# A change to a kernel

A Trainium2 kernel in Tile. Each change is traced through the code before it is run; then its result is given, and at the end why.

## The inputs

The reference program's inputs, by name, type and shape:

~~~text
x: float32 [64, 256, 320]
ctx_2048: float32 [64, 77, 512]
fside_S_0: float32 [256]
L0_xattn_Wq: float32 [320, 320]
L0_xattn_Wk: float32 [320, 512]
L0_xattn_Wv: float32 [320, 512]
L0_xattn_Wk_ip: float32 [320, 512]
L0_xattn_Wv_ip: float32 [320, 512]
L0_xattn_Wo: float32 [320, 320]
L0_xattn_bo: float32 [320]
L1_xattn_W_q: float32 [320, 320]
L1_xattn_W_k: float32 [512, 320]
L1_xattn_W_v: float32 [512, 320]
L1_xattn_W_k_ip: float32 [512, 320]
L1_xattn_W_v_ip: float32 [512, 320]
L1_xattn_W_out: float32 [320, 320]
L1_xattn_b_out: float32 [320]
~~~

## The kernel

This version passes the check below. Parts that the changes do not touch are left out, as marked.

~~~python
from contextlib import ExitStack
import concourse.bass as bass
import concourse.tile as tile
from concourse import mybir
from concourse.masks import make_identity
from concourse._compat import with_exitstack
F32 = mybir.dt.float32
AF = mybir.ActivationFunctionType
ALU = mybir.AluOpType
AX = mybir.AxisListType
PSUM = bass.MemoryType.PSUM
H = 20
D = 16
C = 320
E = 512
S = 256
T = 77
NIP = 4
TT = T - NIP
P = 128
KE = E // P
# ... lines 22 to 28 stand in the diff
R0, R1 = T - M, TT - M
QR = 32
SLOTS = H + 4
UNITS = ((0, 0), (0, 1), (1, 0), (1, 1), (2, 0))
PLACES = (0, 24, 8, 32, 16)
HT = H - 4
NU = 2 * len(UNITS)
LAG = NU + 3
SCALE = D**-0.5
SEM = 0.5
EPS = 1e-12
def keep_order(tc, first):
    before = {}
    kept = {mybir.EngineType.PE, mybir.EngineType.Activation, mybir.EngineType.DVE, mybir.EngineType.Pool}
    for n, ins in enumerate(list(tc.nc.cur_bb.bb.instructions)):
        if ins.engine not in kept and not (ins.engine == mybir.EngineType.SP and n < first):
            continue
# ... lines 46 to 51 left out
        before[ins.engine] = ins
@with_exitstack
def tile_two_cross_attentions(ctx: ExitStack, tc: tile.TileContext, a: dict, out: bass.AP):
    nc = tc.nc
    x_in, c_in, cip_in = a["x"], a["ctx"], a["ctx_ip"]
    NB = x_in.shape[1] // S
    NP = NB // 2
    S2 = 2 * S
    const = ctx.enter_context(tc.tile_pool(name="const", bufs=1))
    big = ctx.enter_context(tc.tile_pool(name="big", bufs=2))
    sp = ctx.enter_context(tc.tile_pool(name="sp", bufs=2))
    small = ctx.enter_context(tc.tile_pool(name="small", bufs=4))
    psc = ctx.enter_context(tc.tile_pool(name="psc", bufs=1, space=PSUM))
    dram = ctx.enter_context(tc.tile_pool(name="dram", bufs=1, space=bass.MemoryType.DRAM))
    ptr = ctx.enter_context(tc.tile_pool(name="ptr", bufs=2, space=PSUM))
    pms = ctx.enter_context(tc.tile_pool(name="pms", bufs=2, space=PSUM))
    def load_chan(name, queue):
        w = const.tile([P, 4, C], F32, tag=name, name=name)
        nc.vector.memset(w[HALF:, 2, :], 0.0)
        nc.vector.memset(w[:HALF, 3, :], 0.0)
        queue.dma_start(w[:, :2, :], a[name][: 2 * P, :].rearrange("(i p) c -> p i c", p=P))
        for b in range(2):
# ... lines 74 to 85 stand in the diff
        queue.dma_start(w, a[name].rearrange("(k p) c -> p k c", p=P))
        return w
    def load_bias(name, queue):
        w = const.tile([P, 3], F32, tag=name, name=name)
        queue.dma_start(w[:, :2], a[name][: 2 * P, :].rearrange("(i p) o -> p (i o)", p=P))
        for b in range(2):
            queue.dma_start(w[b * HALF : (b + 1) * HALF, 2:], a[name][2 * P :, :])
        return w
    cts, xts = {}, {}
    def load_context(p):
        ct = cts[p] = big.tile([P, KE, 2, T], F32, tag="ct", name=f"ct{p}")
        nc.sync.dma_start(
# ... lines 98 to 106 stand in the diff
            queue.dma_start(last[b * HALF : (b + 1) * HALF, :], x_in[2 * P :, t0 + b * S : t0 + (b + 1) * S])
    wv, wq, wo, bo = [None] * 2, [None] * 2, [None] * 2, [None] * 2
    cfs = {}
    def load_rows(i):
        r0 = i * P
        n = min(P, NB * T - r0)
        cf = cfs[i] = sp.tile([P, KE, P], F32, tag="cf", name=f"cf{i}")
        nc.sync.dma_start(cf[:, :, :n], c_in[:, r0 : r0 + n].rearrange("(k p) t -> p k t", p=P))
    def key_columns(l, c0, c1):
        return a[f"wk{l}"].rearrange("(k p) c -> p k c", p=P)[:, :, c0:c1]
    wk = [const.tile([P, KE, 2 * P], F32, tag=f"wk{l}", name=f"wk{l}") for l in range(2)]
    wk_last = const.tile([P, KE, P], F32, tag="wk_last", name="wk_last")
    nc.sync.dma_start(wk[0][:, :, :P], key_columns(0, 0, P))
    load_context(0)
    nc.sync.dma_start(wk[0][:, :, P:], key_columns(0, P, 2 * P))
    for l in range(2):
        nc.sync.dma_start(wk_last[:, :, l * HALF : (l + 1) * HALF], key_columns(l, 2 * P, C))
    wq[0] = load_chan("wq0", nc.scalar)
    load_x(0, nc.scalar)
    load_rows(0)
    wv[0], wv[1] = load_ctx_weight("wv0", nc.sync), load_ctx_weight("wv1", nc.sync)
    load_rows(1)
# ... lines 129 to 136 stand in the diff
        if g == 1:
            queue.dma_start(cip, cip_in.rearrange("(k p) t -> p k t", p=P))
            load_ctx_weight("wkip1", queue, wkip)
        elif g == 3:
            load_ctx_weight("wvip1", queue, wvip)
        elif g == 5:
            wo[0], bo[0] = load_out("wo0", queue), load_bias("bo0", queue)
        elif g == 6:
            wq[1] = load_chan("wq1", queue)
        elif g == 8:
            wo[1], bo[1] = load_out("wo1", queue), load_bias("bo1", queue)
            queue.dma_start(smask, a["smask"])
    ident = const.tile([P, P], F32, tag="ident", name="ident")
    make_identity(nc, ident)
    ones = const.tile([P, P], F32, tag="ones", name="ones")
    nc.vector.memset(ones, 1.0)
    def blocks(name, rows, n, width):
        m = const.tile([P, n], F32, tag=name, name=name)
        nc.gpsimd.memset(m, 1.0)
        nc.gpsimd.affine_select(
            out=m[:rows], in_=m[:rows], pattern=[[-width, n]], compare_op=ALU.is_ge,
            fill=0.0, base=0, channel_multiplier=1,
        )
        nc.gpsimd.affine_select(
            out=m[:rows], in_=m[:rows], pattern=[[width, n]], compare_op=ALU.is_ge,
# ... lines 162 to 164 left out
    head_mask = blocks("head_mask", P, 8, D)
    for n in (4, 2):
        nc.gpsimd.tensor_add(head_mask[:, :n], head_mask[:, :n], head_mask[:, n : 2 * n])
    ip_mask = blocks("ip_mask", H * NIP, H, NIP)
    half = blocks("half", P, 2, M)
    rest0 = blocks("rest0", 8 * R0, 8, R0)
    rest1 = const.tile([P, 4, 2], F32, tag="rest1", name="rest1")
    nc.gpsimd.memset(rest1, 1.0)
    for sign in (1, -1):
        nc.gpsimd.affine_select(
            out=rest1, in_=rest1, pattern=[[-sign * QR, 4], [-sign * R1, 2]], compare_op=ALU.is_ge,
            fill=0.0, base=0 if sign > 0 else R1 - 1, channel_multiplier=sign,
# ... lines 177 to 180 left out
    gv = [const.tile([P, 3, 4, GV], F32, tag=f"gv{b}", name=f"gv{b}") for b in range(2)]
    gr = [const.tile([P, 3, 2, GR], F32, tag=f"gr{b}", name=f"gr{b}") for b in range(2)]
# ... lines 183 to 188 left out
    v_rest = [const.tile([P, C], F32, tag=f"v_rest{b}", name=f"v_rest{b}") for b in range(2)]
    g_rest = [const.tile([P, R0], F32, tag=f"g_rest{b}", name=f"g_rest{b}") for b in range(2)]
    for t in (*v_rest, *g_rest):
        nc.vector.memset(t, 0.0)
    parts1 = [const.tile([P, 5, 2, M], F32, tag=f"parts1{i}", name=f"parts1{i}") for i in range(3)]
    for t in parts1:
        nc.vector.memset(t[:, 4], 0.0)
    vip_rows = dram.tile([NIP * NB, C], F32, tag="vip_rows", name="vip_rows")
    v_rows = {}
    kipT = const.tile([P, 3, NIP * NB], F32, tag="kipT", name="kipT")
    rip = const.tile([P, NIP * NB], F32, tag="rip", name="rip")
    def image_keys(i):
        ps = pms.tile([P, 512], F32, tag="ms", name=f"kip_ps{i}")
        for k in range(KE):
            for r0, r1 in ((0, P),) if i < 2 else ((0, HALF), (HALF, P)):
                nc.tensor.matmul(
                    ps[r0:r1, : NIP * NB], wkip[:, k, i * P : min((i + 1) * P, C)], cip[:, k, :],
                    start=(k == 0), stop=(k == KE - 1),
                )
        nc.scalar.copy(kipT[:, i, :], ps[:, : NIP * NB])
    def image_rows():
        for r0 in range(0, NIP * NB, P):
            n = min(P, NIP * NB - r0)
            ps = pms.tile([P, 512], F32, tag="ms", name=f"vip_ps{r0}")
            for k in range(KE):
                nc.tensor.matmul(
                    ps[:n, :C], cip[:, k, r0 : r0 + n], wvip[:, k, :], start=(k == 0), stop=(k == KE - 1)
                )
            rows = small.tile([P, C], F32, tag="vm", name=f"vip_rows{r0}", bufs=1)
            nc.scalar.copy(rows[:n], ps[:n, :C])
            nc.sync.dma_start(vip_rows[r0 : r0 + n, :], rows[:n])
    def image_norms():
        sq = wkip.rearrange("p k c -> p (k c)")[:, : KE * NIP * NB].rearrange("p (k t) -> p k t", k=KE)
        nc.vector.tensor_mul(sq, cip, cip)
        ps = pms.tile([P, 512], F32, tag="ms", name="ss_ps")
        for k in range(KE):
            nc.tensor.matmul(ps[:, : NIP * NB], ones, sq[:, k, :], start=(k == 0), stop=(k == KE - 1))
        nc.vector.tensor_scalar_max(rip, ps[:, : NIP * NB], EPS * EPS)
        nc.scalar.activation(rip, rip, AF.Sqrt)
        nc.vector.reciprocal(rip, rip)
    kTs, kbds, qs, vips, aTs = {}, {}, {}, {}, {}
    def keys(l, p, i):
        nt = (T, TT)[l]
        if i == 0:
            kTs[l] = big.tile([P, 2, 2, T], F32, tag=f"kT{l}", name=f"kT{l}_{p}", bufs=1)
        ps = pms.tile([P, 512], F32, tag="ms", name=f"k_ps{l}_{p}_{i}")
        pv = ps[:, : 2 * nt].rearrange("p (b t) -> p b t", b=2)
        for k in range(KE):
            nc.tensor.matmul(
                pv, wk[l][:, k, i * P : (i + 1) * P], cts[p][:, k, :, :nt], start=(k == 0), stop=(k == KE - 1)
            )
        nc.scalar.copy(kTs[l][:, i, :, :nt], pv)
    def last_keys(p):
        ps = pms.tile([P, 512], F32, tag="ms", name=f"kl_ps{p}")
        pv = ps[:, : 2 * T].rearrange("p (b t) -> p b t", b=2)
        for k in range(KE):
            nc.tensor.matmul(pv, wk_last[:, k, :], cts[p][:, k], start=(k == 0), stop=(k == KE - 1))
        for l in range(2):
            nt = (T, TT)[l]
# ... lines 248 to 256 left out
    def keys_by_head(l, p, b):
# ... lines 258 to 265 left out
    def value_rows(i, l):
        n = min(P, NB * T - i * P)
        if l == 0:
            stage[i] = sp.tile([P, 2, C], F32, tag="vs", name=f"vs{i}", bufs=1)
        ps = pms.tile([P, 512], F32, tag="ms", name=f"v_ps{l}_{i}")
        for k in range(KE):
            nc.tensor.matmul(ps[:n, :C], cfs[i][:, k, :n], wv[l][:, k, :], start=(k == 0), stop=(k == KE - 1))
        nc.scalar.copy(stage[i][:n, l, :], ps[:n, :C])
        if l:
            v_rows[i] = dram.tile([P, 2, C], F32, tag="v_rows", name=f"v_rows{i}", bufs=8)
            nc.sync.dma_start(v_rows[i][:n], stage[i][:n])
            if (i + 2) * P < NB * T:
                load_rows(i + 2)
    def from_rows(to, l, p, b, t0, t1):
        r0 = (2 * p + b) * T
        at, end = r0 + t0, r0 + t1
        while at < end:
            i, r = divmod(at, P)
            n = min(P - r, end - at)
            o = at - r0 - t0
            nc.sync.dma_start(to[o : o + n, :], v_rows[i][r : r + n, l, :])
            at += n
    v0s = {}
    fetched = {}
    def values(l, p, b):
        nt = (T, TT)[l]
        rem = nt - M
        vm = small.tile([P, C], F32, tag="vm", name=f"vm{l}_{p}_{b}", bufs=1)
        vr = v_rest[b] if l else small.tile([8 * rem, C], F32, tag="vr", name=f"vr{p}_{b}", bufs=1)
        for e in range(2):
            from_rows(vm[e * M : (e + 1) * M, :], l, p, b, 0, M)
        for i in range(8):
            r = i // 2 * QR + i % 2 * rem if l else i * rem
            from_rows(vr[r : r + rem, :], l, p, b, M, nt)
        fetched[l] = (vm, vr)
    def place_values(l, p, b):
        rem = (T, TT)[l] - M
        vm, vr = fetched[l]
        if l:
            for j in range(2):
                rows = slice(j * M, (j + 1) * M)
                for part in range(2):
                    nc.gpsimd.tensor_copy(
                        gv[b][rows, part, :, T : T + D].rearrange("p (e a) d -> p e a d", e=2),
                        vm[rows, 8 * D * part : 8 * D * (part + 1)].rearrange(
# ... lines 311 to 313 left out
                nc.gpsimd.tensor_copy(
                    gv[b][rows, 2, :, T : T + D].rearrange("p (e a) d -> p e a d", e=2),
                    vm[rows, HT * D + j * QR : HT * D + (j + 1) * QR]
                    .rearrange("p (e d) -> p e d", e=2).unsqueeze(2).broadcast_to([M, 2, 2, D]),
                )
            for r in range(4):
                rows = slice(r * QR, (r + 1) * QR)
                full = [QR, 2, 2, D]
                nc.gpsimd.tensor_tensor(
                    gr[b][rows, :2, :, T - M : T - M + D],
                    vr[rows, : HT * D].rearrange("p (i r e d) -> p r i e d", i=2, r=4, e=2)[:, r],
                    rest1[rows].unsqueeze(1).unsqueeze(3).broadcast_to(full), ALU.mult,
                )
                c0 = HT * D + r % 2 * QR
                nc.gpsimd.tensor_tensor(
                    gr[b][rows, 2, :, T - M : T - M + D], vr[rows, c0 : c0 + QR].rearrange("p (e d) -> p e d", e=2),
                    rest1[rows].unsqueeze(2).broadcast_to([QR, 2, D]), ALU.mult,
                )
            return
        v0, vr0 = v0s[b] = (
            small.tile([P, H // 2, 2, D], F32, tag="v0", name=f"v0_{p}_{b}", bufs=2),
            small.tile([8 * rem, SLOTS, D], F32, tag="vr0", name=f"vr0_{p}_{b}", bufs=2),
        )
        nc.gpsimd.tensor_tensor(
            v0, vm.rearrange("p (j e d) -> p j e d", e=2, d=D),
            half.unsqueeze(1).unsqueeze(3).broadcast_to([P, H // 2, 2, D]), ALU.mult,
        )
        n = 8 * rem
        v = vr[:n].rearrange("p (h d) -> p h d", d=D)
        nc.gpsimd.tensor_tensor(
            vr0[:, :16].rearrange("p (i g) d -> p i g d", g=8),
            v[:, :16].rearrange("p (i g) d -> p i g d", g=8),
            rest0[:n].unsqueeze(1).unsqueeze(3).broadcast_to([n, 2, 8, D]), ALU.mult,
        )
        nc.gpsimd.tensor_tensor(
            vr0[:, 16:].rearrange("p (i g) d -> p i g d", g=4),
            v[:, 16:].unsqueeze(1).broadcast_to([n, 2, 4, D]),
            rest0[:n].rearrange("p (i g) -> p i g", g=4).unsqueeze(3).broadcast_to([n, 2, 4, D]), ALU.mult,
        )
    def image_values(p, b):
        n, r0 = H * NIP, (2 * p + b) * NIP
        vip = vips[p, b] = big.tile([n, C], F32, tag="vip", name=f"vip{p}_{b}", bufs=3)
        for h in range(H):
            nc.sync.dma_start(vip[h * NIP : (h + 1) * NIP, :], vip_rows[r0 : r0 + NIP, :])
    def place_image_values(p, b):
        n, vip = H * NIP, vips[p, b]
        v = vip.rearrange("p (h d) -> p h d", d=D)
        nc.gpsimd.tensor_tensor(v, v, ip_mask[:n].unsqueeze(2).broadcast_to([n, H, D]), ALU.mult)
    grams = {}
    def gram(p, b):
        ct = cts[p]
        ps = pms.tile([P, 512], F32, tag="ms", name=f"g_ps{p}_{b}")
        for k in range(KE):
            nc.tensor.matmul(ps[:TT, :T], ct[:, k, b, :TT], ct[:, k, b, :], start=(k == 0), stop=(k == KE - 1))
        r = rip[:TT, (2 * p + b) * NIP : (2 * p + b + 1) * NIP]
# ... lines 369 to 376 stand in the diff
        gx = g_rest[b]
        for i in range(8):
            r0 = i // 2 * QR + i % 2 * R1
            nc.sync.dma_start(gx[r0 : r0 + R1, :], rows[M:TT, :])
        grams[b] = g
    def place_gram(b):
        g, gx = grams[b], g_rest[b]
        nc.gpsimd.tensor_copy(
            gv[b][:, :, :, :T], g.unsqueeze(1).unsqueeze(1).broadcast_to([P, 3, 4, T])
        )
        full = [P, 3, 2, R0]
        nc.gpsimd.tensor_tensor(
# ... lines 389 to 394 stand in the diff
        if m < 2:
            q = qs[l, p, m] = big.tile([P, S2], F32, tag=f"q{l}{m}", name=f"q{l}_{p}_{m}", bufs=1)
            c = slice(m * P, (m + 1) * P)
            for i in range(2):
                nc.tensor.matmul(ps, wq[l][:, i, c], main[:, i, :], start=(i == 0), stop=False)
            for b in range(2):
                nc.tensor.matmul(ps[:, b * S : (b + 1) * S], wq[l][:, 2 + b, c], last, start=False, stop=(b == 1))
            nc.scalar.copy(q, ps)
            return
        to = [ps[s * HALF : (s + 1) * HALF, :S].rearrange("p (b t) -> p b t", b=2) for s in range(2)]
        for i in range(2):
            for s in range(2):
                nc.tensor.matmul(
                    to[s], wq[l][:, i, C - HALF :],
                    main[:, i, :].rearrange("p (b s t) -> p b s t", b=2, s=2)[:, :, s, :],
                    start=(i == 0), stop=False,
                )
        for b in range(2):
            for s in range(2):
                nc.tensor.matmul(
                    to[s][:, b, :], wq[l][:, 2 + b, C - HALF :], last[:, s * P : (s + 1) * P],
                    start=False, stop=(b == 1),
# ... lines 417 to 442 stand in the diff
    ws, pts = {}, {}
    def eight(t, u):
        return t[:, PLACES[u] : PLACES[u] + 8].rearrange("p (r e) ... -> p r e ...", e=2)
    SEM0 = 4 * T
    def scores(ps, start, stop, l, p, b, u):
        part, s = UNITS[u]
        q, kbd, t0 = qs[l, p, part], kbds[l, b], b * S + s * P
        for r in range(4):
            rows = slice(r * QR, (r + 1) * QR)
            nc.tensor.matmul(
                ps[:, r, 2 * T * l : 2 * T * (l + 1)], q[rows, b, :] if part == 2 else q[rows, t0 : t0 + P],
                kbd[rows, part].rearrange("p e t -> p (e t)"), start=start, stop=stop,
            )
    def shifted(ps, l, p, b, u):
        nt = (T, TT)[l]
        name = f"{l}_{p}_{b}{u}"
        if l and u == 0:
            stats[p, b] = (
                small.tile([P, 2 * H, NIP], F32, tag="att", name=f"att{p}_{b}", bufs=3),
                big.tile([P, 2 * H, NIP + D + 1], F32, tag="sums", name=f"sums{p}_{b}", bufs=3),
                small.tile([P, 2 * H], F32, tag="nrm", name=f"nrm{p}_{b}", bufs=3),
            )
        sc = ps[:, :, 2 * T * l : 2 * T * (l + 1)].rearrange("p r (e t) -> p r e t", t=T)
        mx = small.tile([P, 4, 2], F32, tag="mx", name=f"mx{name}")
        nc.vector.tensor_reduce(mx, sc[:, :, :, :nt], AX.X, ALU.max)
        w = ws[l] = sp.tile([P, 4, 2, T], F32, tag=f"w{l}", name=f"w{name}", bufs=2 - l)
        nc.vector.tensor_tensor(
            w, sc, mx.unsqueeze(3).broadcast_to([P, 4, 2, T]), ALU.subtract
        )
    def exponential(l, g, p, b, u):
# ... lines 473 to 477 left out
        nc.scalar.activation(two[:, :4].rearrange("p (e a) j t -> p (a j) e t", e=2), w[:, :, :, :M], AF.Exp, scale=SCALE)
        nc.scalar.activation(
            rests(two), w[:, :, :, M:TT], AF.Exp, scale=SCALE
        )
        nc.gpsimd.tensor_copy(eight(stats[p, b][0], u), w[:, :, :, TT:])
    def rests(two):
        r = two[:, 4].rearrange("p j (a c) -> p (j a) c", c=QR)
        return r[:, :, : 2 * R1].rearrange("p r (e t) -> p r e t", e=2)
    def normalize(g):
# ... lines 487 to 492 left out
        for t0, t1 in ((0, M), (M, T)):
            nc.gpsimd.tensor_tensor(
                two[:, 8 * t0 : 8 * t1].rearrange("p (h t) -> p h t", h=8), w[:, :, t0:t1],
                sm.unsqueeze(2).broadcast_to([P, 8, t1 - t0]), ALU.mult,
            )
    def transposed(l, p, b, u, w):
        n = P if l else 8 * R0
        part, s = UNITS[u]
        flat = w.rearrange("p i j t -> p (i j t)") if l else w
        ps = ptr.tile([P, 4, P], F32, tag="tr", name=f"tr{l}_{p}_{b}{u}")
        pr = ptr.tile([P, 4, P], F32, tag="tr", name=f"rtr{l}_{p}_{b}{u}")
        for i in range(4):
            nc.tensor.transpose(ps[:, i, :], flat[:, i * P : (i + 1) * P], ident)
        nc.tensor.transpose(pr[:n, 0, :], flat[:, 4 * P : 4 * P + n], ident)
        if l:
            pts[1] = (
                sp.tile([P, 4, P], F32, tag="pt1", name=f"pt1_{p}_{b}_{u}"),
                sp.tile([n, P], F32, tag="pr1", name=f"pr1_{p}_{b}_{u}"),
            )
            nc.scalar.copy(pts[1][0], ps)
            nc.scalar.copy(pts[1][1], pr[:n, 0, :])
            return
        if s == 0:
            pts[0, part] = (
                sp.tile([P, 4, S], F32, tag="pt0", name=f"pt0_{p}_{b}_{part}", bufs=3),
                sp.tile([n, S], F32, tag="pr0", name=f"pr0_{p}_{b}_{part}", bufs=3),
            )
        pt, rt = pts[0, part]
        if part == 2:
            nc.scalar.copy(
                pt[:, :2, :].rearrange("p l (s t) -> p s l t", s=2), ps.rearrange("p (s l) t -> p s l t", s=2)
            )
        else:
            nc.scalar.copy(pt[:, :, s * P : (s + 1) * P], ps)
        nc.scalar.copy(rt[:, s * P : (s + 1) * P], pr[:n, 0, :])
    def semantics(ps, start, stop, p, b, u, rows):
        part, _ = UNITS[u]
        pt, rt = rows
        for i in range(4):
            for j in range(2):
                half_rows = slice(j * M, (j + 1) * M)
                at = SEM0 + i // 2 * GV
                nc.tensor.matmul(
                    ps[:, i % 2 * 2 + j, at : at + GV], pt[half_rows, i, :], gv[b][half_rows, part, i, :],
                    start=start and i < 2, stop=False,
                )
        for r in range(4):
            quarter = slice(r * QR, (r + 1) * QR)
            nc.tensor.matmul(
                ps[:, r, SEM0 : SEM0 + 2 * GV].rearrange("p (e d) -> p e d", d=GV)[:, :, M:],
                rt[quarter, :], gr[b][quarter, part], start=False, stop=stop,
            )
    def by_block(ps):
        return ps[:, :, SEM0 : SEM0 + 2 * GV].rearrange("p r (e t) -> p r e t", t=GV)
    def weighted(ps, p, b, u, w):
        sm = by_block(ps)
        prod = sp.tile([P, 4, 2, TT], F32, tag="prod", name=f"prod{p}_{b}{u}", bufs=1)
        nc.vector.tensor_tensor(
            prod[:, :, :, :M], sm[:, :, :, :M], w[:, :4].rearrange("p (e a) j t -> p (a j) e t", e=2), ALU.mult
        )
        nc.vector.tensor_tensor(prod[:, :, :, M:], sm[:, :, :, M:TT], rests(w), ALU.mult)
# ... lines 554 to 590 stand in the diff
        nc.vector.reciprocal(rec, sums[:, :, NIP + D])
        an = big.tile([P, 2, H, D], F32, tag="an", name=f"an{p}_{b}", bufs=1)
        by_head(an, sums[:, :, NIP : NIP + D], rec)
        return an
# ... lines 595 to 607 stand in the diff
        for s, h0, at in ((0, 0, 0), (1, HT, H), (1, 0, H + 4)):
            m = H if s == 0 else H - HT if h0 else HT
            nc.gpsimd.tensor_tensor(
                to[:, s, h0 : h0 + m], t[:, at : at + m],
                factor[:, at : at + m].unsqueeze(2).broadcast_to([P, m, n]), ALU.mult,
            )
    nums = {}
    full = [P, 2 * H, NIP]
    least = {}
    def image_least(p, b):
        total = stats[p, b][1][:, :, NIP + D]
        t = least[p, b] = small.tile([P, 2 * H], F32, tag="least", name=f"least{p}_{b}", bufs=1)
        nc.gpsimd.tensor_mul(t, total, total)
    def image_squares(p, b):
        r = stats[p, b][2]
        nc.vector.scalar_tensor_tensor(r, least[p, b], EPS * EPS, r, ALU.mult, ALU.max)
# ... lines 624 to 627 left out
    def image_scores(p, b):
        att, sums, r = stats[p, b]
        num = nums[p, b] = small.tile(full, F32, tag="num", name=f"num{p}_{b}", bufs=2)
        nc.vector.reciprocal(r, r)
        nc.gpsimd.tensor_mul(num, sums[:, :, :NIP], r.unsqueeze(2).broadcast_to(full))
        nc.gpsimd.tensor_add(num, num, att)
    def image_shifted(p, b):
        num = nums[p, b]
        most = small.tile([P, 2 * H], F32, tag="most", name=f"most{p}_{b}", bufs=1)
# ... lines 637 to 640 left out
    def image_weights(p, b):
        num = nums[p, b]
        m = small.tile([P, 2, H], F32, tag="imx", name=f"imx{p}_{b}", bufs=1)
# ... lines 644 to 646 left out
        nc.gpsimd.tensor_mul(m, m, smask.unsqueeze(2).broadcast_to([P, 2, H]))
        to = weights[p, b] = small.tile([P, 2, H, NIP], F32, tag="iw", name=f"iw{p}_{b}", bufs=2)
        by_head(to, num, r)
    weights = {}
    def image_transposed(p):
        n = H * NIP
        ps = ptr.tile([P, 4, P], F32, tag="tr", name=f"itr{p}")
        for b in range(2):
            w = weights[p, b].rearrange("p s h t -> p s (h t)")
            for s in range(2):
                nc.tensor.transpose(ps[:n, 2 * b + s, :], w[:, s], ident)
        wT = big.tile([n, S2], F32, tag="iwT", name=f"iwT{p}", bufs=1)
        nc.scalar.copy(wT, ps[:n].rearrange("p j t -> p (j t)"))
        return wT
    def image_attend(p):
        wT = made["wT"]
        both = [pms.tile([P, 512], F32, tag="ms", name=f"ipv{p}_{i}") for i in range(2)]
        for b in range(2):
# ... lines 665 to 701 stand in the diff
            if p == 0:
# ... lines 703 to 722 stand in the diff
            add(1, p, place_values, 0, p, 1)
# ... lines 724 to 775 stand in the diff
    rows_todo, made_rows = [], [0, 1]
    def unit(g):
        return (g // NU, g % NU // len(UNITS), g % len(UNITS)) if 0 <= g < NP * NU else None
    for i in range(2):
# ... lines 780 to 791 stand in the diff
        now = [unit(g), unit(g - LAG)]
# ... lines 793 to 798 stand in the diff
            if before1:
                todo.append((semantics, (*before1[:3], before1[4])))
            for l in range(2):
                if now[l]:
# ... lines 803 to 813 stand in the diff
            new1 = (*last1, pts[1])
        if now[0]:
            exponential(0, g, *now[0])
        if before1:
            prod = weighted(ps, *before1[:4])
        for fn, args in first:
            fn(*args)
        if last0:
            transposed(0, *last0)
        ends = before1 and before1[2] == len(UNITS) - 1
        if before1:
            nc.scalar.copy(eight(stats[before1[:2]][1], before1[2]), by_block(ps)[:, :, :, TT:])
            if ends:
                image_least(*before1[:2])
        if now[1]:
            exponential(1, g, *now[1])
        for fn, args in later.pop(g, ()):
            fn(*args)
        if now[0]:
            normalize(g)
        if before1:
            q, b, u = before1[:3]
            nc.vector.tensor_reduce(eight(stats[q, b][2], u), prod, AX.X, ALU.add)
            if ends:
                image_squares(q, b)
                made["an"] = text_output(q, b)
# ... lines 840 to 842 left out
        for fn, args in second:
            fn(*args)
        if last0:
            q, b, u, _ = last0
            if u == 1:
                attend(q, b, (0,))
            elif u == len(UNITS) - 1:
                attend(q, b, (1, 2))
        for fn, args in third:
            fn(*args)
        if ends:
            image_norm(*before1[:2])
        last0 = (*now[0], ws[0]) if now[0] else None
        before1 = new1
        last1 = (*now[1], ws[1]) if now[1] else None
    keep_order(tc, in_order)
def kernel(**inputs):
# ... lines 860 to 865 left out
    ip_rows = given["ctx_2048"][:, TT:, :].reshape(nb * NIP, E)
    def padded(w):
        rows = np.zeros((H, PAD, C), w.dtype)
        rows[:, :D] = w.reshape(H, D, C)
        return rows.reshape(CP, C)
    laid = {
        "x": given["x"].reshape(nb * S, C).T,
        "ctx": ctx_rows.T,
        "ctx_ip": ip_rows.T,
        "smask": given["fside_S_0"].reshape(S // P, P).T,
# ... lines 876 to 879 left out
        "bo0": given["L0_xattn_bo"].reshape(C, 1),
# ... lines 881 to 886 left out
        "bo1": given["L1_xattn_b_out"].reshape(C, 1),
# ... lines 888 to 896 left out
    out = nc.dram_tensor("out_0_dram", (C, nb * S), F32, kind="ExternalOutput").ap()
# ... lines 898 to 901 left out
    return np.ascontiguousarray(got.T).reshape(nb, S, C)
~~~

## The check

Each version is built for the chip and then run in the instruction-level simulator with its race detector on. The run must end, and the outputs must be finite and agree with the reference within bounds. A version can fail by a data race, a semaphore race, a deadlock, NaN or inf, wrong values, a read of memory that it has not written, or a refusal by the build. The simulator fills memory that was never written with NaN and refuses most reads of bytes that still belong to an earlier tile. Tile gives a tile its slot at its first write; tiles of one tag take their slots in the order in which the code first writes them, while other ready work may be reordered; a deadlock over slots is found when the kernel is built.

## Change 1, to the kernel above

~~~diff
--- before.py
+++ after.py
@@ -22,7 +22,6 @@
 PAD = 32
 CP = H * PAD
 HALF = 64
-CH = (0, 128, 192)
 GV = T + D + 1
 M = 64
 GR = GV - M
@@ -74,12 +73,14 @@
             queue.dma_start(w[b * HALF : (b + 1) * HALF, 2 + b, :], a[name][2 * P :, :])
         return w
     def load_out(name, queue):
-        w = const.tile([P, 3, C], F32, tag=name, name=name)
-        nc.vector.memset(w[:HALF, 2, :], 0.0)
+        w = const.tile([P, 4, C], F32, tag=name, name=name)
+        nc.vector.memset(w[HALF:, 2, :], 0.0)
+        nc.vector.memset(w[:HALF, 3, :], 0.0)
         rows = a[name].rearrange("(h d) c -> h d c", d=PAD)[:, :D, :]
-        for i in range(3):
-            n = min(8, H - 8 * i)
-            queue.dma_start(w[P - n * D :, i, :], rows[8 * i : 8 * i + n])
+        for i in range(2):
+            queue.dma_start(w[:, i, :], rows[8 * i : 8 * i + 8])
+        for b in range(2):
+            queue.dma_start(w[b * HALF : (b + 1) * HALF, 2 + b, :], rows[HT:])
         return w
     def load_ctx_weight(name, queue, into=None):
         w = const.tile([P, KE, C], F32, tag=name, name=name) if into is None else into
@@ -98,9 +99,11 @@
             ct.rearrange("p k b t -> p k (b t)"),
             c_in[:, 2 * p * T : 2 * (p + 1) * T].rearrange("(k p) t -> p k t", p=P),
         )
+    def channels(tag, name, bufs):
+        t = big.tile([P, 2 * S2 + S], F32, tag=tag, name=name, bufs=bufs)
+        return t[:, : 2 * S2].rearrange("p (i t) -> p i t", i=2), t[:, 2 * S2 :]
     def load_x(p, queue=nc.sync):
-        xt = big.tile([P, 2 * S2 + S], F32, tag="x", name=f"x{p}", bufs=4)
-        main, last = xts[p] = xt[:, : 2 * S2].rearrange("p (i t) -> p i t", i=2), xt[:, 2 * S2 :]
+        main, last = xts[p] = channels("x", f"x{p}", 4)
         t0 = p * S2
         queue.dma_start(main, x_in[: 2 * P, t0 : t0 + S2].rearrange("(i p) t -> p i t", p=P))
         for b in range(2):
@@ -129,8 +132,8 @@
     nc.sync.dma_start(wk[1], key_columns(1, 0, 2 * P))
     wkip = big.tile([P, KE, C], F32, tag="x", name="wkip", bufs=4)
     wvip = big.tile([P, KE, C], F32, tag="x", name="wvip", bufs=4)
-    cip = big.tile([P, 3, S2], F32, tag="aT1", name="cip", bufs=1)
-    cip = cip.rearrange("p i t -> p (i t)")[:, : KE * NIP * NB].rearrange("p (k t) -> p k t", k=KE)
+    cip = big.tile([P, 2 * S2 + S], F32, tag="aT1", name="cip", bufs=1)
+    cip = cip[:, : KE * NIP * NB].rearrange("p (k t) -> p k t", k=KE)
     smask = const.tile([P, 2], F32, tag="smask", name="smask")
     def load_more(g):
         queue = nc.sync
@@ -369,8 +372,8 @@
         g = small.tile([P, T], F32, tag="gram", name=f"gram{p}_{b}", bufs=2)
         rows = small.tile([TT, R0], F32, tag="gram_rest", name=f"gram_rest{p}_{b}", bufs=2)
         nc.scalar.copy(g[:M, :M], ps[:M, :M])
-        nc.scalar.copy(rows[:, :R1], ps[:TT, M:TT])
-        nc.vector.tensor_mul(rows[:, R1:], ps[:TT, TT:T], r)
+        nc.scalar.copy(rows, ps[:TT, M:T])
+        nc.gpsimd.tensor_mul(rows[:, R1:], rows[:, R1:], r)
         nc.gpsimd.tensor_scalar_mul(g[:M, M:TT], rows[:M, :R1], 2.0)
         nc.gpsimd.tensor_copy(g[:M, TT:], rows[:M, R1:])
         nc.sync.dma_start(g[M:, :], g[:M, :])
@@ -389,6 +392,27 @@
             gr[b][:, :, :, :R0], gx.unsqueeze(1).unsqueeze(1).broadcast_to(full),
             rest1.unsqueeze(1).unsqueeze(3).broadcast_to(full), ALU.mult,
         )
+    def halves(name, w, src):
+        main, last = src
+        ps = [pms.tile([P, 2, S], F32, tag="ms", name=f"{name}_{b}") for b in range(2)]
+        for k in range(2):
+            for m in range(2):
+                for b in range(2):
+                    nc.tensor.matmul(
+                        ps[b][:, m, :], w[:, k, m * P : (m + 1) * P], main[:, k, b * S : (b + 1) * S],
+                        start=(k == 0 and m == 0), stop=False,
+                    )
+        def rest():
+            for m in range(2):
+                for b in range(2):
+                    rows = slice(b * HALF, (b + 1) * HALF)
+                    nc.tensor.matmul(
+                        ps[b][:, m, :], w[rows, 2 + b, m * P : (m + 1) * P], last[rows, :],
+                        start=False, stop=(m == 1),
+                    )
+            return ps
+        return rest
+    held = {}
     def queries(l, p, m):
         main, last = xts[p]
         ps = pms.tile([P, 512], F32, tag="ms", name=f"q_ps{l}_{p}_{m}")
@@ -417,26 +441,40 @@
                 )
         q = qs[l, p, 2] = big.tile([P, 2, P], F32, tag=f"q{l}2", name=f"q{l}_{p}_2", bufs=1)
         nc.scalar.copy(q.rearrange("p b t -> p (b t)"), ps[:, :S])
-    def project(l, p, m):
-        aT, (main, last) = aTs[l, p], xts[p]
-        ps = pms.tile([P, 512], F32, tag="ms", name=f"o_ps{l}_{p}_{m}")
-        c0, t0 = m * P, p * S2
-        if m < 2:
-            to, ps = main[:, m, :], ps
-            for k in range(3):
-                nc.tensor.matmul(ps, wo[l][:, k, c0 : c0 + P], aT[:, k, :], start=(k == 0), stop=(k == 2))
-        else:
-            to, ps = last, ps[:, :S]
-            for k in range(3):
+    def first_queries(p):
+        rest = halves(f"q_ps0_{p}", wq[0], xts[p])
+        def end():
+            ps = rest()
+            q = big.tile([P, 2, S2], F32, tag="q0", name=f"q0_{p}")
+            for m in range(2):
+                qs[0, p, m] = q[:, m, :]
+            return [lambda b=b: nc.scalar.copy(q[:, :, b * S : (b + 1) * S], ps[b]) for b in range(2)]
+        held["q"] = end
+    def project(l, p):
+        rest = halves(f"o_ps{l}_{p}", wo[l], aTs[l, p])
+        def end():
+            ps = rest()
+            def out_of(m):
+                to = xts[p][0][:, m, :]
                 for b in range(2):
-                    nc.tensor.matmul(
-                        ps[b * HALF : (b + 1) * HALF, :], wo[l][:, k, c0:], aT[:, k, b * S : (b + 1) * S],
-                        start=(k == 0), stop=(k == 2),
-                    )
-        nc.vector.scalar_tensor_tensor(to, ps, bo[l][:, m : m + 1], to, ALU.add, ALU.add)
-        if l and m < 2:
-            nc.sync.dma_start(out[c0 : c0 + P, t0 : t0 + S2], to)
-        elif l:
+                    t = to[:, b * S : (b + 1) * S]
+                    nc.vector.scalar_tensor_tensor(t, ps[b][:, m, :], bo[l][:, m : m + 1], t, ALU.add, ALU.add)
+                if l:
+                    nc.sync.dma_start(out[m * P : (m + 1) * P, p * S2 : (p + 1) * S2], to)
+            return [lambda m=m: out_of(m) for m in range(2)]
+        held["o"] = end
+    def project_last(l, p):
+        (main, last), to = aTs[l, p], xts[p][1]
+        ps = pms.tile([P, 512], F32, tag="ms", name=f"o_ps{l}_{p}_2")[:, :S]
+        c0, t0 = 2 * P, p * S2
+        for k in range(3):
+            for b in range(2):
+                nc.tensor.matmul(
+                    ps[b * HALF : (b + 1) * HALF, :], wo[l][:, k + b * (k == 2), c0:],
+                    main[:, k, b * S : (b + 1) * S] if k < 2 else last, start=(k == 0), stop=(k == 2),
+                )
+        nc.vector.scalar_tensor_tensor(to, ps, bo[l][:, 2:], to, ALU.add, ALU.add)
+        if l:
             for b in range(2):
                 nc.sync.dma_start(out[c0:, t0 + b * S : t0 + (b + 1) * S], to[b * HALF : (b + 1) * HALF, :])
     stats = {}
@@ -554,37 +592,31 @@
         return prod
     def attend(p, b, parts):
         if (0, p) not in aTs:
-            aTs[0, p] = big.tile([P, 3, S2], F32, tag="aT0", name=f"aT0_{p}", bufs=1)
-        ps = pms.tile([P, 512], F32, tag="ms", name=f"pv{p}_{b}_{parts[0]}")
+            aTs[0, p] = channels("aT0", f"aT0_{p}", 1)
+        ps = pms.tile([P, 2, S], F32, tag="ms", name=f"pv{p}_{b}_{parts[0]}")
         vm, vr = v0s[b]
-        for n, i in enumerate(parts):
-            pairs = range(CH[i] // PAD, CH[i] // PAD + 4)
-            def place(j, t0=0, nt=S):
-                return ps[j * PAD : (j + 1) * PAD, n * S + t0 : n * S + t0 + nt]
-            for j, pair in enumerate(pairs):
+        for n, part in enumerate(parts):
+            pairs = [4 * part + j for j in range(4 if part < 2 else 2)]
+            at = [(j + 2 * b * (part == 2)) * PAD for j in range(len(pairs))]
+            for r, pair in zip(at, pairs):
                 nc.tensor.matmul(
-                    place(j), vm[:, pair].rearrange("p e d -> p (e d)"), pts[0, pair // 4][0][:, pair % 4, :],
-                    start=(n == 0), stop=False,
-                )
-            for s in range(2):
-                for j, pair in enumerate(pairs):
-                    if pair >= 8:
-                        s0 = 2 * pair + 4 * s
-                        nc.tensor.matmul(
-                            place(j, s * P, P), vr[:, s0 : s0 + 2].rearrange("p e d -> p (e d)"),
-                            pts[0, 2][1][:, :P], start=False,
-                            stop=(n == len(parts) - 1 and s == 1),
-                        )
-                    elif s == 0:
-                        nc.tensor.matmul(
-                            place(j), vr[:, 2 * pair : 2 * pair + 2].rearrange("p e d -> p (e d)"),
-                            pts[0, pair // 4][1], start=False, stop=(n == len(parts) - 1),
-                        )
-        n = len(parts)
-        nc.scalar.copy(
-            aTs[0, p][:, parts[0] : parts[0] + n, b * S : (b + 1) * S],
-            ps[:, : n * S].rearrange("p (n t) -> p n t", n=n),
-        )
+                    ps[r : r + PAD, n, :], vm[:, pair].rearrange("p e d -> p (e d)"),
+                    pts[0, part][0][:, pair % 4, :], start=(n == 0), stop=False,
+                )
+            for s in range(1 if part < 2 else 2):
+                for r, pair in zip(at, pairs):
+                    s0 = 2 * pair + 4 * s
+                    stop = s == 1 or (part < 2 and (len(parts) == 1 or r not in range(2 * b * PAD, (2 * b + 2) * PAD)))
+                    t = slice(s * P, (s + 1) * P) if part == 2 else slice(0, S)
+                    nc.tensor.matmul(
+                        ps[r : r + PAD, n, t], vr[:, s0 : s0 + 2].rearrange("p e d -> p (e d)"),
+                        pts[0, part][1][:, : t.stop - t.start], start=False, stop=stop,
+                    )
+        main, last = aTs[0, p]
+        t, rows = slice(b * S, (b + 1) * S), slice(b * HALF, (b + 1) * HALF)
+        nc.scalar.copy(main[:, parts[0], t], ps[:, 0, :])
+        if len(parts) == 2:
+            nc.scalar.copy(last[rows, :], ps[rows, 1, :])
     def text_output(p, b):
         sums = stats[p, b][1]
         rec = small.tile([P, 2 * H], F32, tag="rec", name=f"rec{p}_{b}", bufs=2)
@@ -595,13 +627,18 @@
     def text_transposed(p, b):
         an = made["an"]
         if b == 0:
-            aTs[1, p] = big.tile([P, 3, S2], F32, tag="aT1", name=f"aT1_{p}", bufs=1)
+            aTs[1, p] = channels("aT1", f"aT1_{p}", 1)
+        main, last = aTs[1, p]
+        rows = slice(b * HALF, (b + 1) * HALF)
         for s in range(2):
             ps = ptr.tile([P, 4, P], F32, tag="tr", name=f"atr{p}_{b}{s}")
-            for i in range(3):
-                nc.tensor.transpose(ps[:, i, :], an[:, s].rearrange("p h d -> p (h d)")[:, CH[i] : CH[i] + P], ident)
+            t = an[:, s].rearrange("p h d -> p (h d)")
+            for i in range(2):
+                nc.tensor.transpose(ps[:, i, :], t[:, i * P : (i + 1) * P], ident)
+            nc.tensor.transpose(ps[: rows.stop, 2, :], t[:, C - rows.stop :], ident)
             t0 = b * S + s * P
-            nc.scalar.copy(aTs[1, p][:, :, t0 : t0 + P], ps[:, :3])
+            nc.scalar.copy(main[:, :, t0 : t0 + P], ps[:, :2])
+            nc.scalar.copy(last[rows, s * P : (s + 1) * P], ps[rows, 2, :])
     one = const.tile([P, 1], F32, tag="one", name="one")
     def by_head(to, t, factor):
         n = t.shape[2]
@@ -665,37 +702,39 @@
             for i in range(2):
                 rows = slice(i * QR, (i + 1) * QR)
                 nc.tensor.matmul(
-                    both[i][:, b * S : (b + 1) * S], vips[p, b][rows, CH[i] : CH[i] + P],
+                    both[i][:, b * S : (b + 1) * S], vips[p, b][rows, i * P : (i + 1) * P],
                     wT[rows, b * S : (b + 1) * S], start=True, stop=True,
                 )
+        def out_of(i):
+            nc.scalar.copy(t[:, i, :], both[i])
+            if i:
+                nc.gpsimd.tensor_add(aTs[1, p][0], t, aTs[1, p][0])
         t = big.tile([P, 2, S2], F32, tag="ip_out", name=f"ip_out{p}", bufs=1)
-        for i in range(2):
-            nc.scalar.copy(t[:, i, :], both[i])
-        nc.gpsimd.tensor_add(aTs[1, p][:, :2, :], t, aTs[1, p][:, :2, :])
+        return [lambda i=i: out_of(i) for i in range(2)]
     def image_attend_last(p):
-        wT = made["wT"]
+        wT, last = made["wT"], aTs[1, p][1]
         ps = pms.tile([P, 512], F32, tag="ms", name=f"ipv{p}_2")
         for b in range(2):
             nc.tensor.matmul(
-                ps[:, b * S : (b + 1) * S], vips[p, b][:, CH[2] :], wT[:, b * S : (b + 1) * S],
+                ps[b * HALF : (b + 1) * HALF, :S], vips[p, b][:, 2 * P :], wT[:, b * S : (b + 1) * S],
                 start=True, stop=True,
             )
-        last = aTs[1, p][:, 2, :]
-        nc.vector.tensor_add(last, ps, last)
+        nc.vector.tensor_add(last, ps[:, :S], last)
     made = {}
     def fillers(k, p):
-        f = ([], [], [])
+        f = ([], [], [], [])
         def add(half, q, fn, *args):
             if 0 <= q < NP:
                 f[half].append((fn, args))
         if k == 0:
             if p == 0:
-                add(0, p, queries, 0, p, 1)
                 for l in range(2):
                     add(0, p, value_rows, 0, l)
                 add(1, p, values, 0, p, 0)
             add(0, p - 1, gram, p - 1, 0)
-            add(0, p - 3, project, 1, p - 3, 2)
+            add(0, p - 3, project_last, 1, p - 3)
+            if p:
+                add(0, p, place_values, 0, p, 0)
             add(1, p - 1, values, 1, p - 1, 0)
             add(2, p - 2, text_transposed, p - 2, 0)
         elif k == 1:
@@ -703,20 +742,21 @@
                 for l in range(2):
                     add(l, p, value_rows, 1, l)
                 add(1, p, place_values, 0, p, 0)
-            add(0, p - 1, project, 0, p - 1, 0)
-            add(1, p - 1, project, 0, p - 1, 1)
+            add(0, p, queries, 0, p, 2)
+            add(1, p - 1, project, 0, p - 1)
             add(1, p - 1, place_gram, 0)
             add(1, p, keys_by_head, 0, p, 1)
+            add(1, p - 1, keys_by_head, 1, p - 1, 0)
         elif k == 2:
             if p == 0:
                 for i in range(2):
                     add(0, p, keys, 1, p, i)
-            add(0, p - 1, project, 0, p - 1, 2)
+            add(0, p - 1, project_last, 0, p - 1)
             add(1, p - 1, queries, 1, p - 1, 0)
             add(1, p - 1, place_values, 1, p - 1, 0)
             add(1, p, values, 0, p, 1)
         elif k == 3:
-            add(0, p, queries, 0, p, 2)
+            add(0, p - 1, queries, 1, p - 1, 2)
             if p == 0:
                 add(1, p, image_keys, 0)
             add(1, p - 1, queries, 1, p - 1, 1)
@@ -724,52 +764,49 @@
             add(1, p - 1, keys_by_head, 1, p - 1, 1)
             add(1, p + 1, load_x, p + 1)
         elif k == 4:
-            add(0, p + 1, load_context, p + 1)
-            add(0, p - 1, queries, 1, p - 1, 2)
             if p == 0:
                 add(1, p, image_keys, 1)
+            else:
+                add(0, p, keys, 1, p, 0)
             while len(made_rows) * P < min(NB, 2 * (p + 2)) * T:
                 rows_todo.extend((len(made_rows), l) for l in range(2))
                 made_rows.append(rows_todo[-1])
             for n in range(len(rows_todo) // 2):
                 add(1, p, value_rows, *rows_todo.pop(0))
             add(1, p - 1, gram, p - 1, 1)
+            add(1, p + 1, load_context, p + 1)
             add(1, p - 1, values, 1, p - 1, 1)
         elif k == 5:
             if p == 0:
                 add(1, p, image_keys, 2)
             else:
-                for i in range(2):
-                    add(0, p, keys, 1, p, i)
+                add(0, p, keys, 1, p, 1)
+            add(0, p + 1, keys, 0, p + 1, 0)
             add(1, p - 1, place_gram, 1)
             add(2, p - 2, text_transposed, p - 2, 1)
         elif k == 6:
-            while rows_todo:
-                add(0, p, value_rows, *rows_todo.pop(0))
-            for i in range(2):
-                add(1, p + 1, keys, 0, p + 1, i)
+            add(0, p + 1, keys, 0, p + 1, 1)
             add(1, p, place_image_keys, p)
             add(1, p - 1, place_values, 1, p - 1, 1)
             if p == 0:
-                add(1, p, image_norms)
+                add(0, p, image_norms)
+            add(1, p + 1, first_queries, p + 1)
         elif k == 7:
-            add(0, p + 1, queries, 0, p + 1, 0)
+            add(0, p + 1, last_keys, p + 1)
             add(1, p - 2, lambda: made.update(wT=image_transposed(p - 2)))
+            add(2, p - 2, image_attend_last, p - 2)
             add(1, p - 1, image_values, p - 1, 0)
             if p == 0:
                 add(1, p, image_rows)
         elif k == 8:
-            add(0, p + 1, last_keys, p + 1)
-            add(0, p - 2, image_attend_last, p - 2)
-            add(1, p + 1, queries, 0, p + 1, 1)
+            while rows_todo:
+                add(0, p, value_rows, *rows_todo.pop(0))
+            add(1, p + 1, keys_by_head, 0, p + 1, 0)
+            add(1, p - 1, image_values, p - 1, 1)
+            add(3, p - 2, lambda: held.update(i=lambda: image_attend(p - 2)))
+        else:
+            add(0, p - 2, project, 1, p - 2)
             add(1, p + 1, values, 0, p + 1, 0)
-            add(1, p - 1, image_values, p - 1, 1)
-        else:
-            add(0, p - 2, project, 1, p - 2, 0)
-            add(0, p + 1, keys_by_head, 0, p + 1, 0)
-            add(1, p - 2, project, 1, p - 2, 1)
-            add(1, p, keys_by_head, 1, p, 0)
-            add(1, p + 1, place_values, 0, p + 1, 0)
             for b in range(2):
                 add(1, p - 1, place_image_values, p - 1, b)
         return f
@@ -780,12 +817,12 @@
         keys(0, 0, i)
     last_keys(0)
     keys_by_head(0, 0, 0)
-    queries(0, 0, 0)
+    first_queries(0)
     last0 = last1 = before1 = None
     later, early = {}, {}
     for g in range(NP * NU + LAG + 12):
         p, k = divmod(g, NU)
-        first, second, third = fillers(k, p)
+        first, second, third, begin = fillers(k, p)
         if g == NU + 3:
             in_order = len(nc.cur_bb.bb.instructions)
         load_more(g)
@@ -793,6 +830,7 @@
         ps = prod = None
         for fn, args in early.pop(g, ()):
             fn(*args)
+        drains = [fn for what in ("q", "o") if what in held for fn in held.pop(what)()]
         if now[0] or now[1] or before1:
             ps = psc.tile([P, 4, 512], F32, tag="sc", name=f"sc{g}")
             todo = []
@@ -803,11 +841,15 @@
                     todo.append((scores, (l, *now[l])))
             for n, (fn, args) in enumerate(todo):
                 fn(ps, n == 0, n == len(todo) - 1, *args)
-            for l in range(2):
-                if now[l]:
-                    shifted(ps, l, *now[l])
-        if k == 8 and 0 <= p - 2 < NP:
-            image_attend(p - 2)
+        for fn, args in begin:
+            fn(*args)
+        if "i" in held:
+            drains += held.pop("i")()
+        for fn in drains:
+            fn()
+        for l in range(2):
+            if now[l]:
+                shifted(ps, l, *now[l])
         new1 = None
         if last1:
             transposed(1, *last1)
~~~

### Trace

1. Hunks, in order.
- `CH` removed.
- `load_out`: `wo` becomes [P,4,C], with planes 2 and 3 half zero.
- `channels` helper: a [P,1280] tile split into `main` and `last`; `load_x` uses it.
- `cip` takes the new `aT1` shape.
- `gram`: ScalarE copies `ps[:TT, M:T]`, GpSimd scales in SBUF.
- `halves`: two `ms` PSUM tiles, left open until `rest`.
- `first_queries`, `project`, `project_last`: deferred through `held`; new tag `q0`.
- `attend`, `text_transposed`, `image_attend`, `image_attend_last`: new `aT` layout.
- `fillers`: reordered, with a fourth list `begin`.
- Main loop: drains added, `shifted` moved behind them.

2. `load_out`. `rows[HT:]` is 4 heads × 16 = 64 rows, matching `w[b*HALF:(b+1)*HALF, 2+b]`. The memsets cover the other halves, so every byte has a writer.

3. PSUM space: `psc` 4 banks, `ptr` 2, `ms` 2. [P,2,S] fp32 is 2048 B, one bank, so the total stays 8. SBUF per partition: `wo` +2×1280 B, `aT0` and `aT1` −1024 B each. Tag `q0` is 4096 B × 2 bufs = 8192 B, replacing `q00` and `q01` (4096 B). Net +4608 B; the total cannot be formed from the printed lines.

4. `halves` flags. `start=(k == 0 and m == 0)` gives one start per bank. The Trainium skill, PSUM — Partial Sum Buffer, states that a start clears the bits of the whole bank on the quadrants written, and that later groups on disjoint columns then overwrite. So k=0, m=1 overwrites and k=1 adds. In `rest`, b=0 uses rows 0:64 of plane 2 into `ps[0]`, and b=1 rows 64:128 of plane 3 into `ps[1]`: different row tiles, different banks. `stop=(m == 1)` closes each bank once.

5. `ms` slots with held groups: does any other `ms` tile get written between `halves` and its drain?
- Prologue: `first_queries(0)`, then g=0 pops "q", runs `rest` and both copies; `value_rows` in `first` comes afterwards.
- k=6: `first_queries` is the last `ms` user in `second`. `attend` follows only for u=1 or 4, and `last0` at k=6 is unit k=5, u=0. `third` is empty. k=7 drains before `last_keys`.
- k=9: `project` is in `first`; `second` holds only `values` and `place_image_values`. `last0` is k=8, u=3, so no `attend`. The next k=0 drains before `gram`.
- k=8: `image_attend` is written and drained within the trip.
- `attend` runs at k=2, 7 (u=1) and k=5, 0 (u=4), each after that trip's drains.
Both slots are released before the next writer in all four cases.

6. `attend` flags. `parts=(1,2)`, b=0: n=0 starts four quadrants. `stop` is true for r=64, 96 and false for r=0, 32, where part 2 continues: `at`=[0,32], pairs 8, 9, `start=False`, overwriting columns 256:512 whose bits were cleared. For b=1, `at`=[64,96] matches `rows`=64:128. `s0`=16,18 then 20,22, inside `SLOTS`=24; s=1 stops. The removed code wrote the s=0 copy of `main` from the same `pts[0, pair//4]`. `last[rows]` receives heads 16–19, as planes 2 and 3 of `wo` expect.

7. `text_transposed`. b=0: `t[:, 256:]` gives 64 columns to `ps[:64, 2]`. b=1: `t[:, 192:]` gives 128 rows, of which rows 64:128 are channels 256:320. Both copies read only written rows.

8. `project_last`. Plane index `k + b*(k==2)` is 2 for b=0 and 3 for b=1; the full `last` is multiplied by half-zero planes, so both halves must be written. For l=0 at k=2, pair p−1: `attend(p-1,1,(1,2))` ran at k=0. For l=1 at k=0, pair p−3: `text_transposed` ran at k=0 and k=5 of the previous round, `image_attend_last` at k=7. `text_transposed(p-2,0)` in `third` takes the single `aT1` slot after `project_last` in `first` and after the "o" `rest`; the release precedes it.

9. Residual order. `project(0,p-1)` opens at k=1 `second`; `last0` is k=0, u=0, no `attend`. Its drain at k=2 updates `main`, `project_last` updates `last` in `first`, and `queries(1,p-1,0)` reads in `second`. `attend(p,0,(0,))` at k=2 writes the new `aT0` after `project_last` has read the old one. `first_queries(p+1)` reads `x` loaded at k=3.

10. `image_attend_last`. `vips[:, 2*P:]` is 64 columns over 80 rows, output at partitions b×64. It uses `wT` from `second` of k=7, and `vips[p-2]` placed at k=9 of the previous round. One PSUM input on VectorE is legal. `image_attend`'s `t` is assigned before the lambdas run, and its add precedes `project(1)` at k=9.

11. `gram`. `ps[:TT, M:T]` is 73×13, `rows` is [73,13], and the matmul wrote `ps[:TT,:T]`. The GpSimd operands are SBUF only.

12. Moved producers against readers.
- `queries(0,p,2)` at k=1, read at u=4 (k=4). The previous reader was k=9.
- Layer 1 starts at g−13: u=0 at k=3, u=2 at k=5, u=4 at k=7. `q10` is made at k=2, `q11` and `q12` at k=3. The prior pair's u=4, b=1 scores fall at k=2, before the k=3 rewrite.
- `keys(1,p,0)` at k=4, `keys(1,p,1)` at k=5 replace `kTs[1]`. Its readers `keys_by_head(1,p-1,0)` (k=1) and `(1,p-1,1)` (k=3) come earlier. `kbds[1,0]` is written at k=1 and read from k=3; its last earlier read was k=7.
- `keys_by_head(0,p+1,0)` at k=8 follows `keys` (k=5, 6) and `last_keys` (k=7); b=0 scores ended at k=4. The bodies of `last_keys` and `keys_by_head` are partly left out.
- `load_context(p+1)` at k=4 takes the slot of `ct[p-1]`, whose last reader `gram(p-1,1)` is added just before it.

13. Value rows. `values(0,p+1,0)` moved to k=9 and the remaining `rows_todo` to k=8, so rows exist first. Is any earlier read affected? `values(0,p,1)` at k=2 and `values(1,p-1,·)` use rows finished the round before. `cf` slots: `load_rows(i+2)` follows the l=1 read. `stage` can stay half made from k=4 to k=8, on its own tag `vs`.

14. Tag `vm`, bufs=1. k=9 fetches, k=0 `place_values(0,p,0)` in `first` reads, then `values(1,p-1,0)` in `second` writes. At p=NP `add` filters both. `image_rows` at k=7 follows the k=6 placement. Tag `v0`, bufs=2: `v0[p,0]` at k=0 takes the slot of `v0[p-1,0]`, last read at k=5.

15. Tag `x`, 4 slots at p=0: x0, `wkip`, `wvip`, x1. `image_norms` now in `first` of k=6 still follows `image_keys(2)` at k=5; `wkip` is free before x2. Whether `place_image_keys` needs `rip` is left out; the new order supplies it sooner.

16. `q0`, bufs=2: `q0[p+1]` is written at k=7 while `q0[p]` is read until k=8, so two slots suffice.

17. Weighing. No certain fault follows from the printed lines. The riskiest new access is the open group in `halves`, opened by `start=(k == 0 and m == 0)` and closed by `stop=(m == 1)` in `rest`, which the drain line runs ahead of every `first` list. Residual risks are the 4608 B of SBUF growth and the left-out key functions. The forecast is a pass.

Verdict before the run: it passes the check (chance of passing: 66 in 100).

### Result

The version read memory that it had not written, or went out of bounds.

~~~text
RuntimeError: Attempt to read data for sbuf tensor q0_0_210 (id: 45) accessed memory that's uninitialized
~~~

## Trying a fix

The message says that a read of SBUF tensor `q0_0_210` (id 45) found bytes never written. `q0_0` is the tile of `first_queries(0)`. For `q0_0`, that call only holds `end`. At g=0, `held.pop(what)()` runs `rest` and sets `qs[0, 0, m]`, but returns the two `nc.scalar.copy` lambdas unrun. The scores of unit (0, 0, 0) then read `q[rows, t0 : t0 + P]`, and only afterwards does `for fn in drains` run the copies. The prologue line `first_queries(0)`, in place of `queries(0, 0, 0)`, set this off; step 5 checked slots, not this reader. Pair 0's copies have to precede the scores of g=0. Moving all drains ahead of the scores would undo the intended order. Other pairs need nothing: `q0` is copied at k=7 and first read at the next k=0. The drains of `project` and `image_attend` feed no scores of their trip.

~~~diff
--- before.py
+++ after.py
@@ -819,4 +819,6 @@
     keys_by_head(0, 0, 0)
     first_queries(0)
+    for fn in held.pop("q")():
+        fn()
     last0 = last1 = before1 = None
     later, early = {}, {}
~~~

Running `end` and both copies before the loop writes all 1024 columns of `q0_0` before the scores of g=0. `held` is then empty at g=0, and both `ms` slots have their last reader before `value_rows`. No tile or byte is added. The first fault came at the first scores, so it may hide later ones, above all in the moved key functions whose bodies are left out and in the rows of `last`. The printed orders of those look sound. Chance of passing: 80 in 100.

The patched version passed the check.

The run confirms that the prologue copies cure the fault for pair 0, and the pass uncovers no second fault; the patched version was not run on a chip. The copies could equally have been issued at g=0 ahead of the scores. Only their place behind the first scores is given up, an order that could never have been right. The rest of the change stays, its moved producers and drains passing only together, with no hunk tested alone.

## Why change 1 failed

Tile draws dependencies from program order, so a read written before a tile's first write does not wait for that write. The pop returned lambdas, not issued copies. Before the change, `queries(0, 0, 0)` issued its copy within the prologue, ahead of every score.

A chip would be harmed too (not run): the first unit's scores would come from stale SBUF bytes.

The trace in hindsight. Step 5 went wrong: "g=0 pops "q", runs `rest` and both copies". It treated the pop and the copies as one event and asked only about `ms` slots. The last two hunks show `fn(ps, n == 0, n == len(todo) - 1, *args)` standing between the line that collects the drains and `for fn in drains: fn()`.

No step asked who writes pair 0's queries before their first read. Step 12 listed the moved producers and left out `qs[0, p, 0]`. Step 16 checked tag `q0` only in steady state ("written at k=7 while `q0[p]` is read until k=8"), which is right for p ≥ 1 and skips p=0, where drain and first read fall in the same trip.

Step 17's "No certain fault follows from the printed lines" is therefore false; the fault needs no left-out line. The recounted sums of step 3 (8 banks, +4608 B) hold, and the patched version passed with them.

Some smaller statements are also wrong at p=0, without harm. Step 14 puts `image_rows` after a k=6 placement, but `image_rows` runs only at p=0, where `add` filters that placement out; the `vm` read it follows is `place_values(0, 0, 1)` at k=3. Step 13 has `values(0,p,1)` use rows of the round before, but at p=0 those rows are made at k=0 and k=1 of the same round. Step 1 lists `project_last` as deferred through `held`, also without harm: it issues its matmuls and its `scalar_tensor_tensor` where it is called, as step 8 takes it, while `image_attend` does go through `held`.

To carry over. When a change defers a producer's final write into a callback drained inside the loop, run the first trip line by line and check that the callback is called, not merely collected, before the first reader. A prologue call lacks the lead of several trips that the steady state has.
